# Start-up reordering: small weight and bias loads issued from the SP queue, and late-use mask constants built on VectorE after the first group-norm statistics

A Trainium2 kernel in raw Bass, reviewed for correctness before it was run.

## The reference

~~~python
import numpy as np
import jax
import jax.numpy as jnp
def _softmax(x, axis=-1):
    return jax.nn.softmax(x, axis=axis)
def _gelu(x):
    return jax.nn.gelu(x, approximate=True)
def _silu(x):
    return jax.nn.silu(x)
def _sigmoid(x):
    return jax.nn.sigmoid(x)
def _layernorm(x, axis=-1, eps=1e-05):
    m = jnp.mean(x, axis=axis, keepdims=True)
    v = jnp.var(x, axis=axis, keepdims=True)
    return (x - m) / jnp.sqrt(v + eps)
def _scatter_add(tgt, idx, src, axis=0):
    return tgt.at[idx].add(src)
def _segment_sum(src, seg, n):
    return jax.ops.segment_sum(src, seg, n)
kernel_name = 'mk_conv_preact_d2_conv_nhwc1024_r4_ba72b6'
def setup_inputs(seed: int=0):
    np.random.seed(seed)
    _w = jnp.asarray
    def _rec_inputs():
        import jax
        import jax.numpy as jnp
        _gk = jax.random.key(seed)
        x = -0.000125 + 0.9999 * jax.random.normal(jax.random.fold_in(_gk, 1), (8, 16, 16, 256), jnp.float32)
        return x
    x = _rec_inputs()
    def _L0_conv_setup():
        import jax, jax.numpy as jnp
        import numpy as np
        HEADS = 16
        def _self_attention(x, w_qkv, w_out, heads):
            b, t, d = x.shape
            dh = d // heads
            qkv = x @ w_qkv
            q, k, v = jnp.split(qkv, 3, axis=-1)
            split = lambda z: z.reshape(b, t, heads, dh).transpose(0, 2, 1, 3)
            q, k, v = (split(q), split(k), split(v))
            dots = jnp.einsum('bhie,bhje->bhij', q, k) * d ** (-0.5)
            out = jnp.einsum('bhij,bhje->bhie', dots, v)
            out = out.transpose(0, 2, 1, 3).reshape(b, t, d)
            return out @ w_out
        key = jax.random.key(seed)
        ks = jax.random.split(key, 5)
        B, H, W, D = (8, 16, 16, 256)
        s = D ** (-0.5)
        return {'x': jax.random.normal(ks[0], (B, H, W, D), jnp.float32), 'w_qkv0': jax.random.normal(ks[1], (D, 3 * D), jnp.float32) * s, 'w_out0': jax.random.normal(ks[2], (D, D), jnp.float32) * s, 'w_qkv1': jax.random.normal(ks[3], (D, 3 * D), jnp.float32) * s, 'w_out1': jax.random.normal(ks[4], (D, D), jnp.float32) * s}
    _L0_conv_all = _L0_conv_setup()
    _L0_conv_in = {k: v for k, v in _L0_conv_all.items() if k in ('w_qkv0', 'w_out0', 'w_qkv1', 'w_out1')}
    del _L0_conv_all
    def _L1_conv_setup():
        import jax, jax.numpy as jnp
        import numpy as np
        B, H, W, D = (8, 16, 16, 256)
        def _dist(n, dtype):
            i = jnp.arange(n)
            return jnp.square(i[:, None] - i[None, :]).astype(dtype)
        key = jax.random.key(seed)
        ks = jax.random.split(key, 10)
        s = 0.02
        return {'x': jax.random.normal(ks[0], (B, H, W, D), dtype=jnp.float32), 'Wq': jax.random.normal(ks[1], (D, D), dtype=jnp.float32) * s, 'bq': jnp.zeros((D,), dtype=jnp.float32), 'Wk': jax.random.normal(ks[2], (D, D), dtype=jnp.float32) * s, 'bk': jnp.zeros((D,), dtype=jnp.float32), 'Wv': jax.random.normal(ks[3], (D, D), dtype=jnp.float32) * s, 'bv': jnp.zeros((D,), dtype=jnp.float32), 'Wo': jax.random.normal(ks[4], (D, D), dtype=jnp.float32) * s, 'bo': jnp.zeros((D,), dtype=jnp.float32), 'sigma': jnp.ones((1,), dtype=jnp.float32)}
    _L1_conv_all = _L1_conv_setup()
    _L1_conv_in = {k: v for k, v in _L1_conv_all.items() if k in ('Wq', 'bq', 'Wk', 'bk', 'Wv', 'bv', 'Wo', 'bo', 'sigma')}
    del _L1_conv_all
    return {'x': x, 'L0_conv_w_qkv0': _L0_conv_in['w_qkv0'], 'L0_conv_w_out0': _L0_conv_in['w_out0'], 'L0_conv_w_qkv1': _L0_conv_in['w_qkv1'], 'L0_conv_w_out1': _L0_conv_in['w_out1'], 'L1_conv_Wq': _L1_conv_in['Wq'], 'L1_conv_bq': _L1_conv_in['bq'], 'L1_conv_Wk': _L1_conv_in['Wk'], 'L1_conv_bk': _L1_conv_in['bk'], 'L1_conv_Wv': _L1_conv_in['Wv'], 'L1_conv_bv': _L1_conv_in['bv'], 'L1_conv_Wo': _L1_conv_in['Wo'], 'L1_conv_bo': _L1_conv_in['bo'], 'L1_conv_sigma': _L1_conv_in['sigma']}
def reference(x, L0_conv_w_qkv0, L0_conv_w_out0, L0_conv_w_qkv1, L0_conv_w_out1, L1_conv_Wq, L1_conv_bq, L1_conv_Wk, L1_conv_bk, L1_conv_Wv, L1_conv_bv, L1_conv_Wo, L1_conv_bo, L1_conv_sigma):
    import jax
    import jax.numpy as jnp
    def _L0_conv_ref(x, w_qkv0, w_out0, w_qkv1, w_out1):
        import jax, jax.numpy as jnp
        import numpy as np
        HEADS = 16
        def _self_attention(x, w_qkv, w_out, heads):
            b, t, d = x.shape
            dh = d // heads
            qkv = x @ w_qkv
            q, k, v = jnp.split(qkv, 3, axis=-1)
            split = lambda z: z.reshape(b, t, heads, dh).transpose(0, 2, 1, 3)
            q, k, v = (split(q), split(k), split(v))
            dots = jnp.einsum('bhie,bhje->bhij', q, k) * d ** (-0.5)
            out = jnp.einsum('bhij,bhje->bhie', dots, v)
            out = out.transpose(0, 2, 1, 3).reshape(b, t, d)
            return out @ w_out
        b, hh, ww, d = x.shape
        xh = x.transpose(0, 2, 1, 3).reshape(b * ww, hh, d)
        oh = _self_attention(xh, w_qkv0, w_out0, HEADS)
        oh = oh.reshape(b, ww, hh, d).transpose(0, 2, 1, 3)
        xw = x.reshape(b * hh, ww, d)
        ow = _self_attention(xw, w_qkv1, w_out1, HEADS)
        ow = ow.reshape(b, hh, ww, d)
        return oh + ow
    def _L1_conv_ref(x, Wq, bq, Wk, bk, Wv, bv, Wo, bo, sigma):
        import jax, jax.numpy as jnp
        import numpy as np
        B, H, W, D = (8, 16, 16, 256)
        def _dist(n, dtype):
            i = jnp.arange(n)
            return jnp.square(i[:, None] - i[None, :]).astype(dtype)
        b, h, w, d = x.shape
        gw = 1.0 / (2.0 * jnp.square(sigma))
        q = jnp.einsum('bhwd,ed->bhwe', x, Wq) + bq
        k = jnp.einsum('bhwd,ed->bhwe', x, Wk) + bk
        v = jnp.einsum('bhwd,ed->bhwe', x, Wv) + bv
        r_qk = jnp.einsum('bhwd,bhkd->bhwk', q, k) - gw[0] * _dist(w, x.dtype)
        r_attn = jax.nn.softmax(r_qk, axis=-1)
        r_out = jnp.einsum('bhwk,bhkd->bhwd', r_attn, v)
        c_qk = jnp.einsum('bhwd,bgwd->bwhg', q, k) - gw[0] * _dist(h, x.dtype)
        c_attn = jax.nn.softmax(c_qk, axis=-1)
        c_out = jnp.einsum('bwhg,bgwd->bhwd', c_attn, v)
        out = r_out + c_out
        return jnp.einsum('bhwd,ed->bhwe', out, Wo) + bo
    def _gn(v, G=32, eps=1e-05):
        B_, H_, W_, C_ = v.shape
        g = v.reshape(B_, H_, W_, G, C_ // G)
        m = jnp.mean(g, axis=(1, 2, 4), keepdims=True)
        s = jnp.var(g, axis=(1, 2, 4), keepdims=True)
        return ((g - m) / jnp.sqrt(s + eps)).reshape(v.shape)
    def _ln_c(v, eps=1e-06):
        m = jnp.mean(v, axis=-1, keepdims=True)
        s = jnp.var(v, axis=-1, keepdims=True)
        return (v - m) / jnp.sqrt(s + eps)
    def _ln_t(v, eps=1e-05):
        m = jnp.mean(v, axis=-1, keepdims=True)
        s = jnp.var(v, axis=-1, keepdims=True)
        return (v - m) / jnp.sqrt(s + eps)
    def _to_tokens(v):
        B_, H_, W_, C_ = v.shape
        return v.reshape(B_, H_ * W_, C_)
    def _from_tokens(t, like):
        return t.reshape(like.shape)
    x = x + _L0_conv_ref(_gn(x), L0_conv_w_qkv0, L0_conv_w_out0, L0_conv_w_qkv1, L0_conv_w_out1)
    x = x + _L1_conv_ref(_gn(x), L1_conv_Wq, L1_conv_bq, L1_conv_Wk, L1_conv_bk, L1_conv_Wv, L1_conv_bv, L1_conv_Wo, L1_conv_bo, L1_conv_sigma)
    return x
_drawn_inputs = setup_inputs
def setup_inputs(seed=0):
    import zlib
    import numpy as np
    out = dict(_drawn_inputs(seed))
    spreads = {'L1_conv_bq': (0.0, 0.448),
     'L1_conv_bk': (0.0, 0.8),
     'L1_conv_bv': (0.0, 0.1),
     'L1_conv_bo': (0.0, 0.1)}
    factors = {}
    for name, (base, spread) in spreads.items():
        noise = np.random.default_rng([zlib.crc32(name.encode()), seed]).standard_normal(out[name].shape)
        drawn = base * np.exp(spread * noise) if base else spread * noise
        out[name] = jnp.asarray(drawn.astype(out[name].dtype))
    for name, factor in factors.items():
        out[name] = (out[name] * factor).astype(out[name].dtype)
    return out
~~~

## The kernel before

This version passed the check below.

Parts that the change does not touch are left out, as marked.

~~~python
import concourse.bass as bass
from concourse import mybir
from contextlib import ExitStack
FP32 = mybir.dt.float32
FP32R = mybir.dt.float32r
INT32 = mybir.dt.int32
ALU = mybir.AluOpType
ACT = mybir.ActivationFunctionType
AX = mybir.AxisListType
BATCHES, SIDE, DIM = 8, 16, 256
TOKENS = SIDE * SIDE
P = 128
TT = TOKENS // P
CC = DIM // P
HEAD = 16
GROUP = 8
EPS = 1e-5
QUAD = 32
QUADS = P // QUAD
ACT_KV = 3
TILES = 2 * TT
PAIR = 32
PAIRS = P // PAIR
FOUR = 2 * PAIR
HALVES = P // FOUR
SEQS = P // SIDE
FAR = 1.0e30
def tile_of(n):
    return 1 - n // TT, n % TT
def build(nc, x, w_qkv0, w_out0, w_qkv1, w_out1, wq, bq, wk, bk, wv, bv, wo, bo, sigma, out):
    with ExitStack() as ctx:
        def sb(name, shape, dt=FP32):
            return ctx.enter_context(nc.sbuf_tensor(name, shape, dt))
        def sem(name):
            return ctx.enter_context(nc.semaphore(name))
        wqkv_in = sb("wqkv_in", [P, 2, CC, 3 * DIM])
        wqkv_hi = sb("wqkv_hi", [P, 2, CC, 3 * DIM], FP32R)
        wqkv_lo = sb("wqkv_lo", [P, 2, CC, 3 * DIM], FP32R)
        wout_in = sb("wout_in", [P, 2, CC, DIM])
        wout_hi = sb("wout_hi", [P, 2, CC, DIM], FP32R)
        wout_lo = sb("wout_lo", [P, 2, CC, DIM], FP32R)
# ... lines 42 to 46 left out
        wvo_lo = sb("wvo_lo", [P, CC, DIM], FP32R)
        bias_in = sb("bias_in", [P, 3, CC])
        bq_rep = sb("bq_rep", [P, CC, P])
        bv2_rep = sb("bv2_rep", [P, CC, P])
        bo_row = sb("bo_row", [P, DIM])
        bias_out = sb("bias_out", [P, DIM])
        c1 = sb("c1", [P, CC])
        r_col = sb("r_col", [P, CC])
        s0 = sb("s0", [P, 1])
        sig = sb("sig", [P, 1])
        neg_gw = sb("neg_gw", [P, 1])
        iota_row = sb("iota_row", [P, 1], INT32)
        iota_j = sb("iota_j", [P, 4, TOKENS], INT32)
        ji = sb("ji", [P, 4, TOKENS])
        part_i = sb("part_i", [P, 4], INT32)
        pi = sb("pi", [P, 4])
        par_i = sb("par_i", [P, 1], INT32)
        head_scale = sb("head_scale", [P, FOUR // HEAD])
        head_i = sb("head_i", [P, 1], INT32)
        head_f = sb("head_f", [P, 1])
        parity = sb("parity", [P, 2])
        ident = sb("ident", [P, P])
        group_avg = sb("group_avg", [P, P])
        block_mask = sb("block_mask", [P, FOUR])
        row_mask = sb("row_mask", [P, P])
        col_mask = sb("col_mask", [P, TT, TOKENS])
# ... lines 73 to 93 left out
        kv = sb("kv", [P, 2, CC, SEQS, 2, PAIR])
        o_even = sb("o_even", [P, CC, HALVES, FOUR])
        o_tok = sb("o_tok", [P, 2, TT, DIM])
        o_hi = sb("o_hi", [P, 2, CC, TOKENS], FP32R)
# ... lines 98 to 117 left out
        bank = [ctx.enter_context(nc.psum_tensor(f"bank{i}", [P, 512], FP32)) for i in range(8)]
# ... lines 119 to 126 left out
        w_loaded = [sem(f"w_loaded{i}") for i in range(2)]
        wout_loaded, l1_loaded, bias_loaded = sem("wout_loaded"), sem("l1_loaded"), sem("bias_loaded")
        iota_done, const_step, consts_ready = sem("iota_done"), sem("const_step"), sem("consts_ready")
        head_ready = sem("head_ready")
        w_hi_done, w_split = sem("w_hi_done"), sem("w_split")
        fold_ready, fold_hi_done, fold_split = sem("fold_ready"), sem("fold_hi_done"), sem("fold_split")
# ... lines 133 to 136 left out
        stat_sum = [sem(f"stat_sum{k}") for k in range(2)]
        var_ready = [sem(f"var_ready{k}") for k in range(2)]
        rstd_ready = [sem(f"rstd_ready{k}") for k in range(2)]
        coef_ready = [sem(f"coef_ready{k}") for k in range(2)]
        xn_ready = [sem(f"xn_ready{k}") for k in range(2)]
        xn_hi_done = [sem(f"xn_hi_done{k}") for k in range(2)]
        xn_split = [sem(f"xn_split{k}") for k in range(2)]
        res_ready, turned = sem("res_ready"), sem("turned")
        kv_proj, kv_act, kv_dve = sem("kv_proj"), sem("kv_act"), sem("kv_dve")
        v_cleared, v_placed = sem("v_cleared"), [sem(f"v_placed{axis}") for axis in range(2)]
        q_proj, q_taken = sem("q_proj"), sem("q_taken")
        pe_waited = sem("pe_waited")
        kv_ready, o_ready = sem("kv_ready"), sem("o_ready")
        kv_masked, kv_masked_act = sem("kv_masked"), sem("kv_masked_act")
        o_even_done, o_done, ot_ready = sem("o_even_done"), sem("o_done"), sem("ot_ready")
        o_hi_done, o_lo_done = sem("o_hi_done"), sem("o_lo_done")
        y_ready, x1_ready, x1b_ready = sem("y_ready"), sem("x1_ready"), sem("x1b_ready")
        t_ready, t_hi_done, t_lo_done = sem("t_ready"), sem("t_hi_done"), sem("t_lo_done")
        row_ready, row_done = sem("row_ready"), sem("row_done")
        vp_ready, vp_hi_done, vp_lo_done = sem("vp_ready"), sem("vp_hi_done"), sem("vp_lo_done")
        s_ready, logits_done, max_ready = sem("s_ready"), sem("logits_done"), sem("max_ready")
        exp_done, sums_inverted = sem("exp_done"), sem("sums_inverted")
        soft_step, attn_ready = sem("soft_step"), sem("attn_ready")
        at_ready, at_hi_done, at_lo_done = sem("at_ready"), sem("at_hi_done"), sem("at_lo_done")
        pv_ready, out_ready = sem("pv_ready"), sem("out_ready")
        x_dram = x.rearrange("b h w d -> b (h w) d")
        out_dram = out.rearrange("b h w d -> b (h w) d")
        def by_axis(ap, axis):
            return ap.rearrange("p (h w) -> p w h", h=SIDE) if axis == 0 else ap.rearrange("p (h w) -> p h w", h=SIDE)
        def masked(b, n):
            return (kv_masked_act, b + 1) if n == 1 else (kv_masked, (TILES - 1) * b + max(n, 1))
        block = ctx.enter_context(nc.Block())
        @block.sync
        def _(sp):
            def load_x(b):
                sp.dma_start(x_in[:, :, :], x_dram[bass.ds(b, 1), :, :].rearrange("a (t p) d -> p (a t) d", p=P)
                             ).then_inc(x_loaded, 16)
            def store_y(b):
                sp.wait_ge(out_ready, b + 1)
                sp.dma_start(out_dram[bass.ds(b, 1), :, :].rearrange("a (t p) d -> p (a t) d", p=P), y_out[:, :, :]
                             ).then_inc(stored, 16)
            load_x(0)
            sp.dma_start(wqkv_in[:, 1, :, :], w_qkv1.rearrange("(c p) n -> p c n", p=P)).then_inc(w_loaded[1], 16)
            for i, w in enumerate((wq, wk)):
                sp.dma_start(wl1[:, i, :, :], w.rearrange("(c p) n -> p c n", p=P)).then_inc(l1_loaded, 16)
            sp.dma_start(wout_in[:, 0, :, :], w_out0.rearrange("(c p) n -> p c n", p=P)).then_inc(wout_loaded, 16)
            def place_v(b, axis):
                if axis == 1:
                    sp.wait_ge(kv_act, ACT_KV * b + TT)
                else:
                    sp.wait_ge(kv_dve, b + 1)
                for s in range(SEQS):
                    tokens = slice(s * SIDE, (s + 1) * SIDE)
                    sp.dma_start(v_wide[tokens, axis, :, s, :], k_v[tokens, axis, :, 1, :]).then_inc(v_placed[axis], 16)
            def next_x(b):
                sp.wait_ge(xt_ready[0], b)
                sp.wait_ge(res_ready, b)
                load_x(b)
            def batch(b, has_prev, next_batches):
                if next_batches >= 1:
                    place_v(b + 1, 1)
                if next_batches >= 2:
                    next_x(b + 2)
                if next_batches >= 1:
                    place_v(b + 1, 0)
                if has_prev:
                    store_y(b - 1)
            next_x(1)
            sp.wait_ge(v_cleared, 1)
            place_v(0, 1)
            place_v(0, 0)
            batch(0, False, 2)
            with sp.Fori(1, BATCHES - 2) as b:
                batch(b, True, 2)
            batch(BATCHES - 2, True, 1)
            batch(BATCHES - 1, True, 0)
            store_y(BATCHES - 1)
            sp.wait_ge(stored, 16 * BATCHES)
        @block.gpsimd
        def _(pool):
            pool.iota(iota_row[:, :], [[0, 1]], base=0, channel_multiplier=1).then_inc(iota_done, 1)
            for i, pattern in ((0, [[1, 256]]), (3, [[1, 32], [0, 8]]), (1, [[1, 16], [0, 16]]), (2, [[0, 16], [1, 16]])):
                pool.iota(iota_j[:, i, :], pattern, base=0, channel_multiplier=0).then_inc(iota_done, 1)
            def turn(b):
                if not (isinstance(b, int) and b == 0):
                    pool.wait_ge(q_proj, 2 * b)
                pool.wait_ge(xn_hi_done[0], b + 1)
                for c in range(CC):
                    pool.tensor_tensor(xt_lo[:, c, :].rearrange("p (w h) -> p w h", w=SIDE), by_axis(xn[0][:, c, :], 0),
                                       by_axis(xn_hi[0][:, c, :].bitcast(FP32), 0), ALU.subtract)
                for c in range(CC):
                    last = pool.tensor_copy(xt_hi[:, c, :].rearrange("p (w h) -> p w h", w=SIDE), by_axis(xn_hi[0][:, c, :], 0))
                last.then_inc(turned, 1)
            def inverse_root(k, b):
                pool.wait_ge(var_ready[k], b + 1)
                pool.tensor_tensor(rstd[k][:, :], var_eps[k][:, :], minus_half[:, :], ALU.pow).then_inc(rstd_ready[k], 1)
            pool.memset(minus_half[:, :], -0.5).then_inc(iota_done, 1)
            pool.memset(v_wide[:, :, :, :, :], 0.0).then_inc(v_cleared, 1)
            pool.wait_ge(iota_done, 6)
            inverse_root(0, 0)
            turn(0)
            def batch(b, has_prev, has_next):
                if has_next:
                    inverse_root(0, b + 1)
                    turn(b + 1)
                if has_prev:
                    weights(b - 1)
                inverse_root(1, b)
                pool.wait_ge(x1_ready, b + 1)
                pool.wait_ge(out_ready, b)
                for t in range(TT):
                    last = pool.tensor_tensor(x1b[:, t, :], x1[:, t, :], bias_out[:, :], ALU.add)
                last.then_inc(x1b_ready, 1)
            def weights(b):
                pool.wait_ge(sums_inverted, b + 1)
                pool.tensor_tensor(attn[:, :, :], exp_col[:, :, :], inv_sum[:, 1, :].unsqueeze(2).broadcast_to([P, TT, TOKENS]), ALU.mult)
                pool.tensor_tensor(row_weights[:, :, :], exp_row[:, :, :], inv_sum[:, 0, :].unsqueeze(2).broadcast_to([P, TT, P]),
                                   ALU.mult).then_inc(soft_step, 1)
                pool.wait_ge(soft_step, b + 1)
                for t in range(TT):
                    own = attn[:, t, t * P:(t + 1) * P]
                    last = pool.tensor_tensor(own, row_weights[:, t, :], own, ALU.add)
                last.then_inc(attn_ready, 1)
            pool.wait_ge(bias_step, 5)
            batch(0, False, True)
            with pool.Fori(1, BATCHES - 1) as b:
                batch(b, True, True)
            batch(BATCHES - 1, True, False)
        @block.scalar
        def _(act):
            act.dma_start(sig[:, :], sigma.rearrange("(a n) -> a n", a=1).partition_broadcast(P)).then_inc(bias_loaded, 16)
            act.dma_start(wqkv_in[:, 0, :, :], w_qkv0.rearrange("(c p) n -> p c n", p=P)).then_inc(w_loaded[0], 16)
            for i, w in ((3, wo), (2, wv)):
                act.dma_start(wl1[:, i, :, :], w.rearrange("(c p) n -> p c n", p=P)).then_inc(l1_loaded, 16)
            act.dma_start(wout_in[:, 1, :, :], w_out1.rearrange("(c p) n -> p c n", p=P)).then_inc(wout_loaded, 16)
            for i, vector in enumerate((bq, bk, bv)):
                act.dma_start(bias_in[:, i, :], vector.rearrange("(c p) -> p c", p=P), allow_slow_non_contiguous=True).then_inc(bias_loaded, 16)
            act.dma_start(bo_row[:, :], bo.rearrange("(a n) -> a n", a=1).partition_broadcast(P)).then_inc(bias_loaded, 16)
            def copy_residual(b):
                act.wait_ge(x_loaded, 16 * (b + 1))
                act.wait_ge(x1_ready, b)
                act.activation(x_res[:, :, :], x_in[:, :, :], ACT.Copy).then_inc(res_ready, 1)
            def normalise(k, b):
                act.wait_ge(coef_ready[k], b + 1)
                act.wait_ge(xn_split[k], b)
                if k == 0:
                    act.wait_ge(turned, b)
                for c in range(CC):
                    last = act.activation(xn[k][:, c, :], trans_bank[:, c * TOKENS:(c + 1) * TOKENS], ACT.Identity,
                                          bias=nbias[k][:, c:c + 1], scale=rstd[k][:, c:c + 1])
                last.then_inc(xn_ready[k], 1)
            def take_kv(b, i):
                axis, t = tile_of(i)
                src = proj_bank[i]
                act.wait_ge(kv_proj, TILES * b + i + 1)
                act.activation(k_v[:, axis, t, :, :].rearrange("p i d -> p (i d)"), src[:, :], ACT.Copy).then_inc(kv_act, 1)
            def take_q(b, i):
                act.wait_ge(q_proj, 2 * b + i + 1)
                act.activation(q[:, 1 - i, :, :].rearrange("p c n -> p (c n)"), q_bank[i][:, :], ACT.Copy).then_inc(q_taken, 1)
            def mask_kv(b):
                act.wait_ge(kv_ready, TILES * b + 2)
                for head in range(FOUR // HEAD):
                    own = slice(head % 2 * HEAD, (head % 2 + 1) * HEAD)
                    last = act.activation(kv[:, 1, :, :, head // 2, own].rearrange("p c s e -> p (c s) e"),
                                          kv_bank[1][:, :].rearrange("p (a e) -> p a e", e=PAIR)[:, :, own], ACT.Copy,
                                          scale=head_scale[:, head:head + 1])
                last.then_inc(kv_masked_act, 1)
            def take_even(b, n):
                act.wait_ge(o_ready, TILES * b + n + 1)
                for r in range(HALVES):
                    src = qkv_bank[r][:, :CC * 2 * FOUR].rearrange("p (c s a) -> p c s a", c=CC, s=2)
                    last = act.activation(o_even[:, :, r, :], src[:, :, 0, :], ACT.Copy, scale=parity[:, 0:1])
                last.then_inc(o_even_done, 1)
            def split_o(b, axis):
                act.wait_ge(ot_ready, 2 * b + 2 - axis)
                for c in range(CC):
                    last = act.activation(by_axis(o_hi[:, axis, c, :], axis),
                                          ot_bank[1 - axis][:, c * TOKENS:(c + 1) * TOKENS].rearrange("p (s i) -> p s i", s=SIDE), ACT.Copy)
                last.then_inc(o_hi_done, 1)
            def exponentials(b, t):
                act.wait_ge(max_ready, b + 1)
                act.activation(exp_row[:, t, :], log_row[:, t, :], ACT.Exp, bias=neg_max[:, 0, t:t + 1],
                               accum_out=exp_sum[:, 0, t:t + 1])
# ... lines 320 to 369 left out
            act.wait_ge(const_step, 1)
            act.activation(head_f[:, :], head_i[:, :], ACT.Copy).then_inc(head_ready, 1)
            high_qkv(1)
            copy_residual(0)
            high_qkv(0)
            normalise(0, 0)
            act.wait_ge(consts_ready, 2)
            act.wait_ge(wout_loaded, 32)
            act.activation(wout_hi[:, :, :, :].rearrange("p a c n -> p (a c n)"),
                           wout_in[:, :, :, :].rearrange("p a c n -> p (a c n)"), ACT.Copy).then_inc(w_hi_done, 1)
            def high_fold(dst, step):
                act.wait_ge(fold_ready, step)
                act.activation(dst[:, :, :].rearrange("p c n -> p (c n)"), y_bank[:, :], ACT.Copy).then_inc(fold_hi_done, 1)
            high_fold(g_hi, 1)
            for i in range(ACT_KV):
                take_kv(0, i)
            take_q(0, 0)
            take_q(0, 1)
            high_fold(wvo_hi, 3)
            attention(0, False, True)
            project(0, False, True)
            with act.Fori(1, BATCHES - 1) as b:
                attention(b, True, True)
                project(b, True, True)
            attention(BATCHES - 1, True, False)
            project(BATCHES - 1, True, False)
            high_t(BATCHES - 1)
            high_values(BATCHES - 1)
            exponentials(BATCHES - 1, 0)
            exponentials(BATCHES - 1, 1)
            split_attn(BATCHES - 1)
        @block.vector
        def _(dve):
            steps = [0]
            def const(inst):
                inst.then_inc(const_step, 1)
                steps[0] += 1
                dve.wait_ge(const_step, steps[0])
            dve.wait_ge(iota_done, 1)
            for i, (shift_by, keep) in enumerate(((0, 0x7f), (4, 0x7f), (0, 15), (3, 0x7f))):
                dve.tensor_scalar(part_i[:, i:i + 1], iota_row[:, :], shift_by, keep, ALU.logical_shift_right, ALU.bitwise_and)
            dve.tensor_scalar(head_i[:, :], iota_row[:, :], 4, 3, ALU.logical_shift_right, ALU.bitwise_and)
            const(dve.tensor_scalar(par_i[:, :], iota_row[:, :], 4, 1, ALU.logical_shift_right, ALU.bitwise_and))
            dve.tensor_copy(pi[:, :], part_i[:, :])
            dve.wait_ge(iota_done, 3)
            dve.tensor_copy(ji[:, 0, :], iota_j[:, 0, :])
            const(dve.tensor_copy(ji[:, 3, :], iota_j[:, 3, :]))
            dve.tensor_scalar(ident[:, :], ji[:, 0, 0:P], pi[:, 0:1], None, ALU.is_equal)
            dve.tensor_scalar(group_avg[:, :], ji[:, 3, 0:P], pi[:, 3:4], 1.0 / GROUP, ALU.is_equal, ALU.mult).then_inc(consts_ready, 1)
            dve.wait_ge(iota_done, 5)
            const(dve.tensor_copy(ji[:, 1:3, :], iota_j[:, 1:3, :]))
            dve.wait_ge(head_ready, 1)
            dve.tensor_scalar(head_scale[:, :], ji[:, 0, 0:FOUR // HEAD], head_f[:, :], None, ALU.is_equal)
            dve.tensor_scalar(block_mask[:, :], ji[:, 1, 0:FOUR], head_f[:, :], None, ALU.is_equal)
            const(dve.tensor_copy(parity[:, 1:2], par_i[:, :]))
            dve.tensor_scalar(parity[:, 0:1], parity[:, 1:2], -1.0, 1.0, ALU.mult, ALU.add).then_inc(consts_ready, 1)
            def statistics(k, b):
                dve.wait_ge(xt_ready[k], b + 1)
                for c in range(CC):
                    last = dve.bn_stats(moments[k][:, c, :], trans_bank[:, c * TOKENS:(c + 1) * TOKENS])
                last.then_inc(norm_step[k], 1)
                dve.wait_ge(norm_step[k], 4 * b + 1)
                dve.memset(gate[:, :], 0.0)
                for c in range(CC):
                    last = dve.bn_aggr(mv[k][:, c, :], moments[k][:, c, :])
                last.then_inc(stat_in[k], 1)
            def spread(k, b):
                dve.wait_ge(stat_sum[k], 2 * b + 1)
                dve.tensor_copy(gmean[k][:, :], stat_bank[:, 0:CC]).then_inc(norm_step[k], 1)
                dve.wait_ge(norm_step[k], 4 * b + 2)
                dve.tensor_tensor(shift[k][:, 0, :], mv[k][:, :, 0], gmean[k][:, :], ALU.subtract).then_inc(norm_step[k], 1)
                dve.wait_ge(norm_step[k], 4 * b + 3)
                dve.tensor_tensor(shift[k][:, 1, :], shift[k][:, 0, :], shift[k][:, 0, :], ALU.mult).then_inc(norm_step[k], 1)
                dve.wait_ge(norm_step[k], 4 * b + 4)
                dve.tensor_tensor(shift[k][:, 0, :], shift[k][:, 1, :], mv[k][:, :, 1], ALU.add).then_inc(stat_in[k], 1)
            def variance(k, b):
                dve.wait_ge(stat_sum[k], 2 * b + 2)
                dve.tensor_scalar(var_eps[k][:, :], stat_bank[:, CC:2 * CC], EPS, None, ALU.add).then_inc(var_ready[k], 1)
            def coefficients(k, b):
                dve.wait_ge(rstd_ready[k], b + 1)
                dve.scalar_tensor_tensor(nbias[k][:, :], gmean[k][:, :], -1.0, rstd[k][:, :], ALU.mult, ALU.mult).then_inc(coef_ready[k], 1)
            def split_xn(k, b):
                dve.wait_ge(xn_ready[k], b + 1)
                dve.tensor_copy(xn_hi[k][:, :, :], xn[k][:, :, :]).then_inc(xn_hi_done[k], 1)
                dve.wait_ge(xn_hi_done[k], b + 1)
                dve.tensor_tensor(xn_lo[k][:, :, :], xn[k][:, :, :], xn_hi[k][:, :, :].bitcast(FP32), ALU.subtract).then_inc(xn_split[k], 1)
            def take_kv(b, i):
                axis, t = tile_of(i)
                src = proj_bank[i]
                dve.wait_ge(kv_act, ACT_KV * (b + 1))
                dve.wait_ge(kv_proj, TILES * b + i + 1)
                dve.tensor_copy(k_v[:, axis, t, :, :].rearrange("p i d -> p (i d)"), src[:, :]).then_inc(kv_dve, 1)
            def mask_kv(b, n):
                dve.wait_ge(kv_ready, TILES * b + n + 1)
                for pair in range(2):
                    last = dve.tensor_tensor(kv[:, n % 2, :, :, pair, :].rearrange("p c s e -> p (c s) e"),
                                             kv_bank[n % 2][:, :].rearrange("p (a e) -> p a e", e=PAIR),
                                             block_mask[:, pair * PAIR:(pair + 1) * PAIR].unsqueeze(1).broadcast_to([P, CC * SEQS, PAIR]),
                                             ALU.mult)
                last.then_inc(kv_masked, 1)
            def take_odd(b, n):
                axis, t = tile_of(n)
                dve.wait_ge(o_even_done, TILES * b + n + 1)
                for r in range(HALVES):
                    src = qkv_bank[r][:, :CC * 2 * FOUR].rearrange("p (c s a) -> p c s a", c=CC, s=2)
                    last = dve.scalar_tensor_tensor(
                        o_tok[:, axis, t, :].rearrange("p (c a) -> p c a", c=CC)[:, :, r * FOUR:(r + 1) * FOUR],
                        src[:, :, 1, :], parity[:, 1:2], o_even[:, :, r, :], ALU.mult, ALU.add)
                last.then_inc(o_done, 1)
            def split_o(b, axis):
# ... lines 480 to 485 left out
            def logits(b, s_bank):
                dve.wait_ge(row_done, b + 1)
                dve.wait_ge(s_ready, TT * (b + 1))
                for t in range(TT):
                    dve.scalar_tensor_tensor(log_row[:, t, :], s_bank[:, t * TOKENS + t * P:t * TOKENS + (t + 1) * P],
                                             row_term[:, t:t + 1], row_mask[:, :], ALU.add, ALU.add)
                    last = dve.scalar_tensor_tensor(log_col[:, t, :], s_bank[:, t * TOKENS:(t + 1) * TOKENS],
                                                    row_term[:, t:t + 1], col_mask[:, t, :], ALU.add, ALU.add)
                last.then_inc(logits_done, 1)
            def maxima(b):
# ... lines 496 to 502 left out
            def final_sum(b):
# ... lines 504 to 506 left out
                dve.tensor_tensor(y_out[:, :, :].rearrange("p t d -> p (t d)"), pv_bank[:, :],
                                  x1b[:, :, :].rearrange("p t d -> p (t d)"), ALU.add).then_inc(out_ready, 1)
            def invert_sums(b):
                dve.wait_ge(exp_done, TT * (b + 1))
                dve.reciprocal(inv_sum[:, :, :], exp_sum[:, :, :]).then_inc(sums_inverted, 1)
            def last_weights():
                dve.wait_ge(sums_inverted, BATCHES)
                for t in range(TT):
                    last = dve.tensor_scalar(attn[:, t, :], exp_col[:, t, :], inv_sum[:, 1, t:t + 1], None, ALU.mult)
                last.then_inc(soft_step, 1)
                dve.wait_ge(soft_step, BATCHES)
                for t in range(TT):
                    own = attn[:, t, t * P:(t + 1) * P]
                    last = dve.scalar_tensor_tensor(own, exp_row[:, t, :], inv_sum[:, 0, t:t + 1], own, ALU.mult, ALU.add)
                last.then_inc(attn_ready, 1)
            def low_t(b):
                dve.wait_ge(t_hi_done, b + 1)
                for c in range(CC):
                    last = dve.scalar_tensor_tensor(t_lo[:, c, :], t_bank[:, c * TOKENS:(c + 1) * TOKENS], c1[:, c:c + 1],
                                                    t_hi[:, c, :].bitcast(FP32), ALU.add, ALU.subtract)
                last.then_inc(t_lo_done, 1)
            def take_row_term(b):
                dve.wait_ge(row_ready, b + 1)
                dve.tensor_scalar(row_term[:, :], stat_bank[:, 2 * CC:2 * CC + TT], s0[:, :], None, ALU.add).then_inc(row_done, 1)
            def low_values(b):
                dve.wait_ge(vp_hi_done, b + 1)
# ... lines 533 to 545 left out
                mask_kv(b, 2)
                if has_next:
                    variance(0, b + 1)
                take_odd(b, 1)
                if has_next:
                    coefficients(0, b + 1)
                mask_kv(b, 3)
                if has_next:
                    split_xn(0, b + 1)
                split_o(b, 1)
                take_odd(b, 2)
                if has_prev:
                    logits(b - 1, vp_bank)
                    maxima(b - 1)
                take_odd(b, 3)
                split_o(b, 0)
            def project(b, has_prev, has_next):
                if has_prev:
                    invert_sums(b - 1)
                dve.wait_ge(y_ready, b + 1)
                dve.wait_ge(res_ready, b + 1)
                dve.wait_ge(x1b_ready, b)
                dve.tensor_tensor(x1[:, :, :].rearrange("p t d -> p (t d)"), y_bank[:, :],
                                  x_res[:, :, :].rearrange("p t d -> p (t d)"), ALU.add).then_inc(x1_ready, 1)
                if has_next:
                    take_kv(b + 1, 3)
                statistics(1, b)
                if has_prev:
                    split_attn(b - 1)
                spread(1, b)
                variance(1, b)
                coefficients(1, b)
                split_xn(1, b)
                if has_next:
                    mask_kv(b + 1, 0)
                if has_prev:
                    final_sum(b - 1)
            def low_qkv(axis):
                dve.wait_ge(w_hi_done, 2 - axis)
                dve.scalar_tensor_tensor(wqkv_lo[:, axis, :, 0:DIM], wqkv_in[:, axis, :, 0:DIM], DIM ** -0.5,
                                         wqkv_hi[:, axis, :, 0:DIM].bitcast(FP32), ALU.mult, ALU.subtract)
                dve.tensor_tensor(wqkv_lo[:, axis, :, DIM:3 * DIM], wqkv_in[:, axis, :, DIM:3 * DIM],
                                  wqkv_hi[:, axis, :, DIM:3 * DIM].bitcast(FP32), ALU.subtract).then_inc(w_split, 1)
            statistics(0, 0)
            spread(0, 0)
            variance(0, 0)
            low_qkv(1)
            coefficients(0, 0)
            split_xn(0, 0)
            low_qkv(0)
            dve.wait_ge(wot_ready, 1)
            dve.tensor_copy(wo_t[:, :, :].rearrange("p c n -> p (c n)"), kv_bank[1][:, :]).then_inc(wot_done, 1)
            dve.wait_ge(w_hi_done, 3)
            dve.tensor_tensor(wout_lo[:, :, :, :].rearrange("p a c n -> p (a c n)"), wout_in[:, :, :, :].rearrange("p a c n -> p (a c n)"),
                              wout_hi[:, :, :, :].rearrange("p a c n -> p (a c n)").bitcast(FP32), ALU.subtract).then_inc(w_split, 1)
            def low_fold(lo, hi, step):
                dve.wait_ge(fold_hi_done, step)
                dve.tensor_tensor(lo[:, :, :].rearrange("p c n -> p (c n)"), y_bank[:, :],
                                  hi[:, :, :].rearrange("p c n -> p (c n)").bitcast(FP32), ALU.subtract).then_inc(fold_split, 1)
            low_fold(g_lo, g_hi, 1)
            dve.wait_ge(bias_loaded, 5 * 16)
            dve.memset(scratch[:, 0, 0:P], 1.0).then_inc(bias_step, 1)
            dve.wait_ge(bias_step, 1)
            for c in range(CC):
                dve.tensor_scalar(bq_rep[:, c, :], scratch[:, 0, 0:P], bias_in[:, 0, c:c + 1], None, ALU.mult)
                last = dve.tensor_scalar(bv2_rep[:, c, :], scratch[:, 0, 0:P], bias_in[:, 2, c:c + 1], 2.0, ALU.mult, ALU.mult)
            last.then_inc(bias_step, 1)
            const(dve.tensor_tensor(neg_gw[:, :], sig[:, :], sig[:, :], ALU.mult))
            const(dve.tensor_scalar(neg_gw[:, :], neg_gw[:, :], -2.0, None, ALU.mult))
            dve.reciprocal(neg_gw[:, :], neg_gw[:, :])
            for t in range(TT):
                last = dve.tensor_scalar(hcol[:, t:t + 1], pi[:, 1:2], float(t * SIDE // TT), None, ALU.add)
            const(last)
            masks = [(row_mask[:, :], P, 2, pi[:, 2:3], 1, pi[:, 1:2])]
            masks += [(col_mask[:, t, :], TOKENS, 1, hcol[:, t:t + 1], 2, pi[:, 2:3]) for t in range(TT)]
            for i, (mask, width, along, mine, across, same) in enumerate(masks):
                if i == 1:
                    take_kv(0, 3)
                inside, dist = scratch[:, 0, 0:width], scratch[:, 1, 0:width]
                dve.tensor_scalar(dist, ji[:, along, 0:width], mine, None, ALU.subtract)
                const(dve.tensor_scalar(inside, ji[:, across, 0:width], same, None, ALU.is_equal))
                const(dve.tensor_tensor(dist, dist, inside, ALU.mult))
                const(dve.tensor_tensor(dist, dist, dist, ALU.mult))
                dve.tensor_scalar(inside, inside, -1.0, FAR, ALU.add, ALU.mult)
                const(dve.tensor_scalar(dist, dist, neg_gw[:, :], None, ALU.mult))
                const(dve.tensor_tensor(mask, dist, inside, ALU.add))
            dve.wait_ge(fold_ready, 2)
            dve.tensor_copy(r_col[:, :], stat_bank[:, 8:8 + CC])
            dve.tensor_copy(c1[:, :], stat_bank[:, 10:10 + CC]).then_inc(bias_step, 1)
            dve.tensor_copy(s0[:, :], stat_bank[:, 12:13]).then_inc(bias_step, 1)
            dve.tensor_tensor(bias_out[:, :], kv_bank[0][:, 0:DIM], bo_row[:, :], ALU.add).then_inc(bias_step, 1)
            low_fold(wvo_lo, wvo_hi, 2)
            mask_kv(0, 0)
# ... lines 639 to 655 left out
        def _(pe):
            def product(dst, pairs, first=True, final=True):
                passes = [(a, b) for (a_hi, a_lo), (b_hi, b_lo) in pairs
                          for a, b in ((a_hi, b_hi), (a_hi, b_lo), (a_lo, b_hi))]
                for i, (a, b) in enumerate(passes):
                    last = pe.matmul(dst, a, b, start=(first and i == 0), stop=(final and i == len(passes) - 1))
                return last
# ... lines 663 to 713 left out
            def queries(b, n):
# ... lines 715 to 721 left out
                for r in range(HALVES):
                    rows = slice(FOUR * r, FOUR * (r + 1))
                    for c in range(CC):
                        for quad in range(QUADS):
                            first = t * P + quad * QUAD
                            last = pe.matmul(qkv_bank[r][quad * QUAD:(quad + 1) * QUAD, c * 2 * FOUR:(c + 1) * 2 * FOUR],
                                             q[rows, axis, c, first:first + QUAD],
                                             kv[rows, n % 2, c, 2 * quad:2 * quad + 2, :, :], start=True, stop=True)
# ... lines 730 to 833 left out
            def project(b, has_prev, has_next):
# ... lines 835 to 848 left out
                if has_prev:
                    weighted_values(b - 1, 1)
            pe.wait_ge(consts_ready, 1)
            transpose_x(0)
            group_mean(0, 0)
# ... lines 854 to 872 left out
            pe.wait_ge(bias_step, 2)
            for i, (weight, vector) in enumerate(((0, 1), (1, 0))):
                for m in range(CC):
                    for e in range(CC):
                        pe.matmul(stat_bank[:, 8 + 2 * i + m:9 + 2 * i + m], wl1[:, weight, e, m * P:(m + 1) * P],
                                  bias_in[:, vector, e:e + 1], start=(e == 0), stop=(e == CC - 1))
            for e in range(CC):
                pe.matmul(stat_bank[:, 12:13], bq_rep[:, e, :], bias_in[:, 1, e:e + 1], start=(e == 0), stop=(e == CC - 1))
            pe.wait_ge(wot_done, 1)
            for e in range(CC):
# ... lines 883 to 908 left out
_INS = ['x', 'L0_conv_w_qkv0', 'L0_conv_w_out0', 'L0_conv_w_qkv1', 'L0_conv_w_out1', 'L1_conv_Wq', 'L1_conv_bq',
        'L1_conv_Wk', 'L1_conv_bk', 'L1_conv_Wv', 'L1_conv_bv', 'L1_conv_Wo', 'L1_conv_bo', 'L1_conv_sigma']
_OUTS = [((8, 16, 16, 256), 'float32')]
def kernel(**inputs):
# ... lines 913 to 918 left out
    for name in _INS:
        a = _np.ascontiguousarray(inputs[name])
        arrays[f"in_{name}_dram"] = a
        args.append(nc.dram_tensor(f"in_{name}_dram", a.shape, _mybir.dt.from_np(a.dtype), kind="ExternalInput").ap())
    for i, (shape, dtype) in enumerate(_OUTS):
        dt = _mybir.dt.from_np(_np.dtype(dtype))
        args.append(nc.dram_tensor(f"out_{i}_dram", shape, dt, kind="ExternalOutput").ap())
# ... lines 926 to 929 left out
~~~

## The change

The change shortens the path to the first normalised batch. The second output-projection weight, the three bias vectors, `sigma` and `bo` are now issued from SP, which leaves ScalarE free sooner for its first weight splits. On VectorE, the constants that only later stages need (`ji[:, 1:3]`, `head_scale`, `block_mask`, `parity`) are built in the gaps around `spread(0, 0)` and `variance(0, 0)`, while other engines work on the statistics. `ident` and `group_avg`, which the first transposes and group means need, stay in front.

~~~diff
--- before.py
+++ after.py
@@ -178,9 +178,14 @@
             load_x(0)
             sp.dma_start(wqkv_in[:, 1, :, :], w_qkv1.rearrange("(c p) n -> p c n", p=P)).then_inc(w_loaded[1], 16)
             for i, w in enumerate((wq, wk)):
                 sp.dma_start(wl1[:, i, :, :], w.rearrange("(c p) n -> p c n", p=P)).then_inc(l1_loaded, 16)
-            sp.dma_start(wout_in[:, 0, :, :], w_out0.rearrange("(c p) n -> p c n", p=P)).then_inc(wout_loaded, 16)
+            for i, w in enumerate((w_out0, w_out1)):
+                sp.dma_start(wout_in[:, i, :, :], w.rearrange("(c p) n -> p c n", p=P)).then_inc(wout_loaded, 16)
+            for i, vector in enumerate((bq, bk, bv)):
+                sp.dma_start(bias_in[:, i, :], vector.rearrange("(c p) -> p c", p=P), allow_slow_non_contiguous=True).then_inc(bias_loaded, 16)
+            sp.dma_start(sig[:, :], sigma.rearrange("(a n) -> a n", a=1).partition_broadcast(P)).then_inc(bias_loaded, 16)
+            sp.dma_start(bo_row[:, :], bo.rearrange("(a n) -> a n", a=1).partition_broadcast(P)).then_inc(bias_loaded, 16)
             def place_v(b, axis):
                 if axis == 1:
                     sp.wait_ge(kv_act, ACT_KV * b + TT)
                 else:
@@ -263,16 +268,11 @@
                 batch(b, True, True)
             batch(BATCHES - 1, True, False)
         @block.scalar
         def _(act):
-            act.dma_start(sig[:, :], sigma.rearrange("(a n) -> a n", a=1).partition_broadcast(P)).then_inc(bias_loaded, 16)
             act.dma_start(wqkv_in[:, 0, :, :], w_qkv0.rearrange("(c p) n -> p c n", p=P)).then_inc(w_loaded[0], 16)
             for i, w in ((3, wo), (2, wv)):
                 act.dma_start(wl1[:, i, :, :], w.rearrange("(c p) n -> p c n", p=P)).then_inc(l1_loaded, 16)
-            act.dma_start(wout_in[:, 1, :, :], w_out1.rearrange("(c p) n -> p c n", p=P)).then_inc(wout_loaded, 16)
-            for i, vector in enumerate((bq, bk, bv)):
-                act.dma_start(bias_in[:, i, :], vector.rearrange("(c p) -> p c", p=P), allow_slow_non_contiguous=True).then_inc(bias_loaded, 16)
-            act.dma_start(bo_row[:, :], bo.rearrange("(a n) -> a n", a=1).partition_broadcast(P)).then_inc(bias_loaded, 16)
             def copy_residual(b):
                 act.wait_ge(x_loaded, 16 * (b + 1))
                 act.wait_ge(x1_ready, b)
                 act.activation(x_res[:, :, :], x_in[:, :, :], ACT.Copy).then_inc(res_ready, 1)
@@ -415,15 +415,8 @@
             dve.tensor_copy(ji[:, 0, :], iota_j[:, 0, :])
             const(dve.tensor_copy(ji[:, 3, :], iota_j[:, 3, :]))
             dve.tensor_scalar(ident[:, :], ji[:, 0, 0:P], pi[:, 0:1], None, ALU.is_equal)
             dve.tensor_scalar(group_avg[:, :], ji[:, 3, 0:P], pi[:, 3:4], 1.0 / GROUP, ALU.is_equal, ALU.mult).then_inc(consts_ready, 1)
-            dve.wait_ge(iota_done, 5)
-            const(dve.tensor_copy(ji[:, 1:3, :], iota_j[:, 1:3, :]))
-            dve.wait_ge(head_ready, 1)
-            dve.tensor_scalar(head_scale[:, :], ji[:, 0, 0:FOUR // HEAD], head_f[:, :], None, ALU.is_equal)
-            dve.tensor_scalar(block_mask[:, :], ji[:, 1, 0:FOUR], head_f[:, :], None, ALU.is_equal)
-            const(dve.tensor_copy(parity[:, 1:2], par_i[:, :]))
-            dve.tensor_scalar(parity[:, 0:1], parity[:, 1:2], -1.0, 1.0, ALU.mult, ALU.add).then_inc(consts_ready, 1)
             def statistics(k, b):
                 dve.wait_ge(xt_ready[k], b + 1)
                 for c in range(CC):
                     last = dve.bn_stats(moments[k][:, c, :], trans_bank[:, c * TOKENS:(c + 1) * TOKENS])
@@ -587,9 +580,16 @@
                 dve.tensor_tensor(wqkv_lo[:, axis, :, DIM:3 * DIM], wqkv_in[:, axis, :, DIM:3 * DIM],
                                   wqkv_hi[:, axis, :, DIM:3 * DIM].bitcast(FP32), ALU.subtract).then_inc(w_split, 1)
             statistics(0, 0)
             spread(0, 0)
+            dve.wait_ge(iota_done, 5)
+            const(dve.tensor_copy(ji[:, 1:3, :], iota_j[:, 1:3, :]))
             variance(0, 0)
+            dve.wait_ge(head_ready, 1)
+            dve.tensor_scalar(head_scale[:, :], ji[:, 0, 0:FOUR // HEAD], head_f[:, :], None, ALU.is_equal)
+            dve.tensor_scalar(block_mask[:, :], ji[:, 1, 0:FOUR], head_f[:, :], None, ALU.is_equal)
+            const(dve.tensor_copy(parity[:, 1:2], par_i[:, :]))
+            dve.tensor_scalar(parity[:, 0:1], parity[:, 1:2], -1.0, 1.0, ALU.mult, ALU.add).then_inc(consts_ready, 1)
             low_qkv(1)
             coefficients(0, 0)
             split_xn(0, 0)
             low_qkv(0)
~~~

## The check

The check is the build for the chip, then a run in the instruction-level simulator with its race detector on. The run must end, and the outputs must be finite and agree with the reference within bounds. The ways it can end:

A. it passes
B. a data race: two accesses to the same memory (SBUF, PSUM or DRAM) that nothing orders, a PSUM bank conflict among them
C. a semaphore race: a wait that different increments can meet, or an increment or clear that is not ordered with a wait and can change what the wait sees
D. deadlock or hang: instructions wait on each other for ever, whether the build finds the cycle, the simulator stops, or the run times out
E. NaN or inf turns up in an output or on the way
F. wrong values: finite, but they differ from the reference by more than the check allows
G. a read of memory that was never written or still holds another tile's data, or an access out of bounds
H. the build refuses the kernel: no space, an operand or instruction that the hardware rules do not allow, or a check of the builder such as low-precision accumulation
I. the chip stops the program with an error

## The review, before the run

**Deadlock in the start-up chain (highest risk).** `consts_ready` reaches 2 only after `statistics`, `spread` and `variance` of batch 0, so anyone who needs 2 before then would hang.
- TensorE enters with `pe.wait_ge(consts_ready, 1)`. That increment sits on `group_avg`, which did not move, and `ident` precedes it. So `transpose_x(0)` and `group_mean(0, 0)` can run.
- ScalarE waits for 2 only after `normalise(0, 0)`. That call waits `coef_ready[0]`, which VectorE raises in `coefficients(0, 0)`, after the moved block. The later wait is met almost at once.
- VectorE's `wait_ge(head_ready, 1)` needs ScalarE's `head_f` copy. ScalarE waits only `const_step >= 1` for it, raised by `par_i` at the top of VectorE. ScalarE reaches this before `high_qkv(1)`, so there is no cycle.
- `wait_ge(iota_done, 5)` needs five Pool iotas, all issued before Pool's first wait on VectorE.
- Pool's `inverse_root(0, 0)` needs `var_ready[0]`, raised by `variance(0, 0)` before the `head_ready` wait. `rstd_ready` then serves `coefficients`.
- `variance` needs `stat_sum[0] >= 2`, the reply to the `stat_in` increment at the end of `spread`. No moved instruction lies between TensorE and that input.

**Counts on `const_step`.** `const` numbers its steps in emission order. `par_i` is 1, `ji[:, 3]` is 2, `ji[:, 1:3]` is still 3 and `parity[:, 1:2]` still 4. The `neg_gw` and mask steps follow with the same numbers. ScalarE's wait for 1 is unaffected.

**Data order in the moved block.**
- `block_mask` reads `ji[:, 1]` after the step-3 wait. `head_scale` reads `ji[:, 0]`, complete since step 2. Both read `head_f` after `head_ready`.
- `parity[:, 0:1]` reads `parity[:, 1:2]` after the step-4 wait, which also closes `head_scale` and `block_mask`.
- ScalarE's `mask_kv` and `take_even` follow `consts_ready >= 2`. VectorE's own `mask_kv(0, 0)` and `take_odd` come much later.
- The mask loop reads `ji[:, 1]` and `ji[:, 2]` after `low_qkv(0)` and the first fold, well past step 3.
- The moved instructions touch no PSUM and none of `gmean`, `shift`, `mv` or `var_eps`. The `norm_step` counts 1 to 4 are unchanged.

**DMA moves.**
- `bias_loaded` still receives five increments of 16: three biases, `sig` and `bo_row`. The visible consumer waits `5 * 16`, the full sum, so completion order among them does not matter. The skill's DMA page says a shared semaphore is dangerous for partial counts.
- `wout_loaded` gets 2 × 16 and ScalarE waits 32. VectorE's `wout_lo` follows through `w_hi_done >= 3`.
- `l1_loaded` and both `w_loaded` semaphores keep their transfers.
- TensorE reads `bias_in` after `bias_step >= 2`, which VectorE raises after the wait for 80.
- The destinations are separate SBUF tensors written once, so there is no reuse hazard.
- `wout_in[:, i]` pairs index 0 with `w_out0` and 1 with `w_out1`, as before. `bias_in` keeps the order bq, bk, bv.
- The same access patterns, including `partition_broadcast` and `allow_slow_non_contiguous=True`, were already accepted from ScalarE. SP is also a hardware-descriptor queue and nothing here casts or accumulates.
- SP issues these transfers before `next_x(1)` and does not wait on them. They cannot block `load_x(0)`, which is first.

**Loops and numerics.** The steady-state `Fori` bodies are untouched. No arithmetic changed, so the values should match the earlier version.

**Least trust.** The place is the omitted TensorE start-up after `group_mean(0, 0)`. If it waited for `consts_ready >= 2` before sending the second statistic, `variance(0, 0)` would never finish. TensorE reads none of the moved constants in the code shown, so such a wait would have no purpose. A hidden partial wait on `bias_loaded` is the other gap, and `sig` is visibly consumed only after 80.

Chances: A 94%, B 1.5%, C 1%, D 2%, E 0.3%, F 0.5%, G 0.4%, H 0.2%, I 0.1%.

Forecast: A

## The result

The version passed the check.

## Which parts matter

Each of these was run through the same check:

- the change without its part at lines 182 to 182 (from `sp.dma_start(wout_in[:, 0, :, :], w_out0.rearrange("(c p) n -> p c n",`) of the kernel before: deadlocked ("DeadlockException: Deadlock detected! / simulate(): machine quiescent with 64 timeline(s) still parked — deadlock: /   core 0 I-1000: parked on DeviceAcquire { device: Engine { engine: PE, component: WAIT_STAGE }, role: OTHER, parts: DeviceParts { mask: 65535, mode: 0 } }")
- the change without its part at lines 271 to 274 (from `act.dma_start(wout_in[:, 1, :, :], w_out1.rearrange("(c p) n -> p c n"`) of the kernel before: failed with a data race ("RaceCondition: Single-core race (core 0) / WRITE(wout_in) without proper synchronization with prior op WRITE(wout_in) that updates wout_loaded to 16, but this WRITE only waited on wout_loaded >= 0. Both are SDMA packets (numbered per (queue, engine) ring, over the whole run, in the order their producers registered them): prior is packets on HWDGE queue of Activation (qActDynamicHW) engines 0,1,2,3,4,5,6,7,8,9,10,11,12,13,14,15 (#3 on engine 0); current is packets on HWDGE queue of SP (qSPDynamicHW) engines 0,1,2,3,4,5,6,7,8,9,10,11,12,13,14,15 (#5 on eng")
- the change without its part at lines 419 to 425 (from `dve.wait_ge(iota_done, 5)`) of the kernel before: passed the check

## Why

**Start-up chain.** The moved block raises `consts_ready` to 2 later than before, so every reader of that count has to tolerate the delay.
- TensorE's visible entry wait is `pe.wait_ge(consts_ready, 1)`. It is met by `group_avg`, which did not move.
- ScalarE's `act.wait_ge(consts_ready, 2)` comes after `normalise(0, 0)`, which waits for `coef_ready[0]`. VectorE issues the moved block before `coefficients(0, 0)`, so ScalarE needs nothing new.
- The block's own `dve.wait_ge(head_ready, 1)` is met by the `head_f` copy. ScalarE issues that copy before `high_qkv(1)`, after waiting, in the code shown, for `const_step` 1.
- Making the deletion without the insertion would leave `consts_ready` at 1 and park ScalarE at its wait for 2 (not run).

**Order inside the block.** `block_mask` reads `ji[:, 1]` only after `const(dve.tensor_copy(ji[:, 1:3, :], iota_j[:, 1:3, :]))`. That call waits for its own increment. `parity[:, 0:1]` likewise follows the `const` around `parity[:, 1:2]`. `const` takes its number from `steps[0]` in emission order, so moving the calls together keeps waits and increments matched. Replacing the first `const` by a bare copy would leave that read without a wait on the same engine (not run).

**Every load issued once.** `wout_loaded` gets two increments of 16, against `act.wait_ge(wout_loaded, 32)`. `bias_loaded` gets three biases, `sig` and `bo_row`, which is 80, against `dve.wait_ge(bias_loaded, 5 * 16)`. The DMA page of the Trainium skill says a semaphore shared by transfers in flight proves nothing at a partial count. The visible waits use the full sum, so the queue and the order of completion do not matter. TensorE reads `bias_in` after `bias_step` 2, which VectorE raises after the wait for 80.

**The SP part left out.** Of the seven loads that this part issues from SP, `w_out0` alone is then made, and nobody makes the other six. In code order, the remaining increment is in SP's opening loads and brings `wout_loaded` to 16. ScalarE's wait for 32 stands after `normalise(0, 0)`, just before the `wout_hi` copy that raises `w_hi_done`. VectorE's `dve.wait_ge(w_hi_done, 3)` stands after `low_qkv(0)` and before its wait for 80 on `bias_loaded`. So ScalarE waits for an increment that no instruction makes, and VectorE waits for ScalarE. TensorE's wait for `bias_step` 2 depends on VectorE in turn. The tool reports "machine quiescent with 64 timeline(s) still parked" and names I-1000, parked on acquiring the PE engine's `WAIT_STAGE`. Which semaphore wait PE stands at is not shown.

**The ScalarE deletion left out.** `w_out1`, the biases and `bo_row` are then loaded from both queues. The detector stops at "WRITE(wout_in) without proper synchronization with prior op WRITE(wout_in)", with the prior write on the Activation queue and the current one on SP. The two writes carry the same data, but nothing orders them. The counts would also reach 48 and 144 in total, so waits for 32 and 80 would no longer mean that all loads had landed.

These two runs show that the SP addition and the ScalarE deletion must go together.

**The early constants kept.** This run passed. If the later insertion stayed in that run, the block is emitted twice. The second emission writes the same values and `consts_ready` reaches 3, above every visible wait. The printed description does not say whether the insertion stayed. Either way, deleting the early copy is not needed for correctness.

**Not settled.** No run shows the `sig` deletion left out, or the insertion left out alone. The hidden TensorE start-up is covered only by the pass. No timing is shown, so nothing says the change is faster.

## On a chip

The pass shows order and values in the simulator, and nothing shown was run on a chip. The DMA page of the Trainium skill says transfers issued from SP and ACT run on the same 16 engines, and that issuing from several engines at once saves only issue time. Any gain in start-up time on a chip is therefore open.

## The review in hindsight

The forecast was right. Two steps decided it.

The first was summing the increments against the full waits: "`bias_loaded` still receives five increments of 16" and "`wout_loaded` gets 2 × 16 and ScalarE waits 32". The run without the SP part deadlocked, as missing increments on those counts would make it.

The second was "The destinations are separate SBUF tensors written once". The run with the ScalarE loads kept broke exactly that and was reported as a race on `wout_in`.

The walk through `consts_ready` was also sound. It placed ScalarE's wait for 2 behind `coef_ready[0]`, and so behind the moved block.

The place given least trust was a hidden TensorE wait for `consts_ready >= 2`. The pass shows that no such wait blocks the start.

The review gave most of its space to the position of the constants. In the runs shown, leaving out the SP addition or the ScalarE deletion of loads broke the change; the later insertion of the constants left out alone was not run. The early copy of the constants could stay and the check still passed.

## What to carry to other kernels

When loads move from one issuing queue to another, check that each destination is loaded exactly once in the new version. A load lost on both sides starves a wait for the full count, and a load kept on both sides is a write-write race, even when the data are equal, unless something orders the two writes. Sum the increments per semaphore and compare them with each wait, since, while several transfers on one semaphore are in flight, a count short of all of them does not prove that any one has landed. When constants are moved later, list every wait that needs their increment and check that nothing the new position depends on stands behind such a wait. Check also that each reader of the constants is still ordered after the new position.
